# A change to a kernel

A Trainium2 kernel in Tile for eight cores. Each change is traced through the code before it is run; then its result is given, and at the end why.

## The inputs

From the reference program:

~~~python
kernel_name = 'mk_prb_d1_jaxref_r4_10e0ce'
~~~

The reference program's inputs, by name, type and shape, before any split over the cores:

~~~text
L0_attn_x: bfloat16 [2, 2048, 256]
L0_attn_W_in: bfloat16 [256, 1024]
L0_attn_conv_w: bfloat16 [512, 4]
L0_attn_conv_b: bfloat16 [512]
L0_attn_W_x: bfloat16 [512, 96]
L0_attn_W_dt: bfloat16 [64, 512]
L0_attn_b_dt: bfloat16 [512]
L0_attn_A_log: bfloat16 [512, 16]
L0_attn_D: bfloat16 [512]
L0_attn_W_out: bfloat16 [512, 256]
L0_ffn_ln1_g: bfloat16 [256]
L0_ffn_ln1_b: bfloat16 [256]
L0_ffn_ln2_g: bfloat16 [256]
L0_ffn_ln2_b: bfloat16 [256]
L0_ffn_wq: bfloat16 [256, 256]
L0_ffn_bq: bfloat16 [256]
L0_ffn_wk: bfloat16 [256, 256]
L0_ffn_bk: bfloat16 [256]
L0_ffn_wv: bfloat16 [256, 256]
L0_ffn_bv: bfloat16 [256]
L0_ffn_wo: bfloat16 [256, 256]
L0_ffn_bo: bfloat16 [256]
L0_ffn_gate_w: bfloat16 [256, 8]
L0_ffn_gate_b: bfloat16 [8]
L0_ffn_w1: bfloat16 [8, 256, 1024]
L0_ffn_b1: bfloat16 [8, 1024]
L0_ffn_w2: bfloat16 [8, 1024, 256]
L0_ffn_b2: bfloat16 [8, 256]
~~~

## The kernel

This version passes the check below. Parts that the changes do not touch are left out, as marked.

~~~python
from contextlib import ExitStack
import concourse.bass as bass
from concourse import mybir
from concourse.kernels.custom_comms import collective
from concourse.kernels.custom_comms.operand import DstId, remote_transfer
from concourse.kernels.custom_comms.subchip_allgather import NODE, plan
from concourse.libnrt import PhysicalAddress
ACT = mybir.ActivationFunctionType
ALU = mybir.AluOpType
AX = mybir.AxisListType
BF = mybir.dt.bfloat16
F32 = mybir.dt.float32
I32 = mybir.dt.int32
I16 = mybir.dt.int16
U32 = mybir.dt.uint32
EPS = 1e-5
ALPHA2 = 3.75 * 3.75
QUADS = [[0, 1, 2, 3], [4, 5, 6, 7]]
NBLK = 11
def input_shard_spec():
    return {
        "L0_attn_x": ("core_a", None, None),
        "L0_attn_W_dt": (None, ("core_b", "hbm")),
        "L0_attn_b_dt": (("core_b", "hbm"),),
        "L0_attn_A_log": (("core_b", "hbm"), None),
        "L0_attn_D": (("core_b", "hbm"),),
    }
def kernel(tc, ins, outs):
    nc = tc.nc
    P = {k.replace("L0_attn_", "a_").replace("L0_ffn_", "f_"): v for k, v in ins.items()}
    V, S, G, T, SY = nc.vector, nc.scalar, nc.gpsimd, nc.tensor, nc.sync
    with ExitStack() as es:
        p0 = es.enter_context(tc.tile_pool(name="p0", bufs=1))
        att = es.enter_context(tc.tile_pool(name="att", bufs=1))
        ps = es.enter_context(tc.tile_pool(name="ps", bufs=1, space=bass.MemoryType.PSUM))
        mb = es.enter_context(tc.tile_pool(name="mb", bufs=1))
        st_es = ExitStack()
        st = st_es.enter_context(tc.tile_pool(name="st", bufs=1))
        def SP(nm):
            return ps.tile([128, 2, 512], F32, name=nm, tag="S", bufs=2)
        def MP(shape, dt=F32, nm="m"):
            return ps.tile(shape, dt, name=nm, tag="m", bufs=1)
        def YP(shape, dt=F32, nm="y"):
            return ps.tile(shape, dt, name=nm, tag="y", bufs=2)
        def quad_exchange(out, src_of):
            same = plan(4, 0) == plan(4, 1)
            with tc.collective(replica_groups=[list(range(8))], shared_outs=[out], sems=2) as tcc:
                passed = tcc.remote_sem_update_broadcast(tcc.sems[1]).ins
                for arm in tc.SwitchCoreId([mybir.EngineType.Pool], n=NODE if same else 4 * NODE):
                    me = plan(4, arm.node_id_4 & 1)[arm.pa.phys]
                    transfers = []
                    for d, w in enumerate(me.writes):
                        pa = PhysicalAddress.from_phys(w.dst)
                        transfers.append(remote_transfer(dst_ids=[DstId(rid=pa.rid, pnc=pa.pnc)], dma_engine_mask=w.engines,
                                                         remote_sem=tcc.sems[0].sem, src=src_of(d), dst=out[:, me.rank, :]))
                    tcc.remote_dma_fused(transfers)
                tcc.wait_inc(tcc.sems[0], 16, acquire=[out])
                tcc.wait_inc(tcc.sems[1], passed.remote_sem_inc(), acquire=[out])
        ET = mybir.EngineType
# ... lines 60 to 62 left out
        def wload(nm, src, pool, eng, n):
            t = pool.tile([128, 2, n], BF, name=nm)
            eng.dma_start(out=t[:], in_=src.rearrange("(k p) f -> p k f", p=128))
            return t
        def vecload(nm, src, n, eng, pool=p0):
            tb = pool.tile([128, n], BF, name=nm + "b")
            eng.dma_start(out=tb[:], in_=src[:].rearrange("(k p) -> p k", p=128))
            tf = pool.tile([128, n], F32, name=nm)
            return tb, tf
        wq = wload("wq", P["f_wq"][:, :], st, S, 256)
        wk = wload("wk", P["f_wk"][:, :], st, S, 256)
        c4 = SY.partition_id() % 4
        xo = p0.tile([128, 4, 256], BF, name="xo")
        SY.dma_start(out=xo[:], in_=x[0, bass.ds(c4 * 512, 512), :].rearrange("(t p) f -> p t f", p=128))
        xh = st.tile([3, 256], BF, name="xh")
        SY.dma_start(out=xh[:], in_=x[0, bass.ds((c4 * 512 + 2045) % 2048, 3), :])
        win = wload("win", P["a_W_in"][:, :], st, SY, 1024)
        cwb = st.tile([128, 2048], BF, name="cwb")
        SY.dma_start(out=cwb[:], in_=P["a_conv_w"][:, :].rearrange("c j -> (c j)").unsqueeze(0).to_broadcast([128, 2048]))
        g1b, g1 = vecload("g1", P["f_ln1_g"], 2, S)
        b1b, b1v = vecload("b1v", P["f_ln1_b"], 2, S)
        bq_pad = p0.tile([128, 4], BF, name="bq_pad")
# ... lines 85 to 88 left out
        wx = st.tile([128, 4, 96], BF, name="wx")
        S.dma_start(out=wx[:], in_=P["a_W_x"][:, :].rearrange("(k p) f -> p k f", p=128))
        wv = wload("wv", P["f_wv"][:, :], st, SY, 256)
        bv_bc = p0.tile([128, 256], BF, name="bv_bc")
        SY.dma_start(out=bv_bc[:], in_=P["f_bv"][:].unsqueeze(0).to_broadcast([128, 256]))
        wdt = st.tile([64, 128], BF, name="wdt")
        SY.dma_start(out=wdt[:], in_=P["a_W_dt"][:, :])
        Dv_b, Dv = vecload("Dv", P["a_D"], 1, SY)
        bdt_b, bdt = vecload("bdt", P["a_b_dt"], 1, SY)
        alog_b = p0.tile([128, 16], BF, name="alog_b")
        SY.dma_start(out=alog_b[:], in_=P["a_A_log"][:, :])
        bo_bc = p0.tile([128, 256], BF, name="bo_bc")
        SY.dma_start(out=bo_bc[:], in_=P["f_bo"][:].unsqueeze(0).to_broadcast([128, 256]))
        wout = p0.tile([128, 4, 256], BF, name="wout")
        wo_pad = p0.tile([128, 4, 256], BF, name="wo_pad")
        gb_bc = p0.tile([128, 8], BF, name="gb_bc")
        gwb = p0.tile([128, 2, 8], BF, name="gwb")
        b1e = p0.tile([128, 1024], BF, name="b1e")
        b2e = p0.tile([128, 256], BF, name="b2e")
        ident = p0.tile([128, 128], BF, name="ident")
        identf = p0.tile([128, 128], F32, name="identf")
        onesf = p0.tile([128, 128], F32, name="onesf")
        onesb = p0.tile([128, 128], BF, name="onesb")
        V.memset(onesb[:], 1.0)
        V.memset(onesf[:], 1.0)
        G.affine_select(out=ident[:], in_=onesb[:], compare_op=ALU.is_equal, fill=0.0, base=0, pattern=[[-1, 128]], channel_multiplier=1)
        epst = p0.tile([128, 1], F32, name="epst")
        V.memset(epst[:], EPS)
        tiny = p0.tile([128, 1], F32, name="tiny")
        V.memset(tiny[:], 1e-6)
        jk = p0.tile([128, 1], F32, name="jk")
        S.activation(jk[:], epst[:], ACT.Sqrt)
        av0 = ps.tile([128, 2, 256], F32, name="av0")
        V.memset(av0[:], 0.0)
        wqp = st.tile([128, 2, 4, 128], BF, name="wqp")
        wkp = st.tile([128, 2, 4, 128], BF, name="wkp")
        V.memset(wqp[:], 0.0)
        V.memset(wkp[:], 0.0)
        hm = st.tile([3, 4], F32, name="hm")
        hmo = st.tile([3, 1], F32, name="hmo")
        aux1 = p0.tile([128, 1], F32, name="aux1")
        bmask = st.tile([128, 128], BF, name="bmask")
        self4 = p0.tile([128, 4], F32, name="self4")
        bsum4 = p0.tile([128, 4], BF, name="bsum4")
        xnh = st.tile([128, 256], BF, name="xnh")
# ... lines 134 to 143 left out
        pg4 = G.partition_id() % 4
        G.tensor_copy(hmo[:], hm[:, bass.ds(pg4, 1)])
        wu = ps.tile([128, 2, 128], F32, name="wu", tag="y", bufs=2)
        for i in range(60):
            T.matmul(wu[:, i % 2, :], lhsT=ident[:], rhs=ident[:], start=True, stop=True)
        stt = st.tile([128, 21, 6], F32, name="stt")
        mv = p0.tile([128, 21, 2], F32, name="mv")
        sq2 = st.tile([128, 2, 5], F32, name="sq2")
        rr = p0.tile([128, 2, 5], F32, name="rr")
        nn = p0.tile([128, 2, 5], F32, name="nn")
        G.memset(mv[:, 20, :], 1.0)
        def ln_stats(t, src):
            V.bn_stats(out=stt[:, t, :], in_=src)
            V.bn_aggr(out=mv[:, t, :], in_=stt[:, t, :])
        eps2 = p0.tile([128, 1], F32, name="eps2")
        V.memset(eps2[:], EPS * EPS)
        def rstd(sl):
            S.activation(sq2[:, 0, :], mv[:, sl, 1], ACT.Sqrt, bias=epst[:])
            S.activation(sq2[:, 1, :], mv[:, sl, 1], ACT.Sqrt, bias=eps2[:], scale=1.0 + EPS)
            V.reciprocal(rr[:], sq2[:])
            V.scalar_tensor_tensor(nn[:], mv[:, sl, 0].unsqueeze(1).to_broadcast([128, 2, 5]), -1.0, rr[:], ALU.mult, ALU.mult)
        OWN = slice(16, 21)
# ... lines 166 to 171 left out
        V.bn_stats(out=stt[0:3, 20, :], in_=xh[:])
        for t in range(4):
            V.bn_aggr(out=mv[:, 16 + t, :], in_=stt[:, 16 + t, :])
        V.bn_aggr(out=mv[0:3, 20, :], in_=stt[0:3, 20, :])
# ... lines 176 to 178 left out
        wkg = st.tile([128, 2, 512], BF, name="wkg")
        for k in range(2):
            V.tensor_scalar(wkg[:, k, :], wkp[:, k].rearrange("p g c -> p (g c)"), g1[:, k:k + 1], None, ALU.mult)
        wc = [st.tile([128, 2, 512], BF, name=f"wc{j}") for j in range(4)]
        def wcmul(j, eng):
            cwj = cwb[:].rearrange("p (c j) -> p j c", j=4)[:, j, :]
            eng.tensor_tensor(wc[j][:], win[:, :, 0:512], cwj.unsqueeze(1).to_broadcast([128, 2, 512]), ALU.mult)
        qbias = p0.tile([128, 4], F32, name="qbias")
# ... lines 187 to 193 left out
        mblk = st.tile([128, 4, 128], BF, name="mblk")
        def bank_bf(tile):
            return tile[:].rearrange("p a b -> p (a b)").bitcast(BF)[:, 0:1024].rearrange("p (k n) -> p k n", k=2)
        hnTo = st.tile([128, 2, 512], BF, name="hnTo")
        xnTo = st.tile([128, 2, 515], BF, name="xnTo")
        tp = bank_bf(SP("tp"))
        hn = st.tile([128, 4, 256], BF, name="hn")
# ... lines 201 to 207 left out
        kbias = p0.tile([128, 4], F32, name="kbias")
# ... lines 209 to 214 left out
        xn = st.tile([128, 4, 256], BF, name="xn")
# ... lines 216 to 222 left out
        kv0m = st.tile([128, 1600], BF, name="kv0m")
        k13m = st.tile([128, 1536], BF, name="k13m")
        kv0 = att.tile([128, 4, 1600], BF, name="kv0")
        k13 = att.tile([128, 4, 1536], BF, name="k13")
        vm = kv0m[:, 512:1600].rearrange("p (t h c) -> p t h c", t=4, h=16)
        G.memset(vm[:, :, :, 0:1], 1.0)
        def qk_mm(w, g, tile):
            for k in range(2):
                T.matmul(tile, lhsT=w[:, k, g, :], rhs=hnTo[:, k, :], start=(k == 0), stop=(k == 1))
# ... lines 232 to 241 left out
        def kslice(g, kt):
            if g == 0:
                return kv0[:, kt // 4, 128 * (kt % 4):128 * (kt % 4) + 128]
            return k13[:, kt // 4, 512 * (g - 1) + 128 * (kt % 4):512 * (g - 1) + 128 * (kt % 4) + 128]
        def vslice(h, kt):
            c = 512 + 272 * (kt % 4) + 17 * h
            return kv0[:, kt // 4, c:c + 17]
        cvh = st.tile([128, 4], F32, name="cvh")
        V.tensor_copy(cvb[:], cvb_b[:])
        V.tensor_scalar(cvh[:], cvb[:], 0.5, None, ALU.mult)
        wxh = st.tile([128, 4, 96], BF, name="wxh")
        V.tensor_scalar(wxh[:], wx[:], 0.5, None, ALU.mult)
        qT0 = st.tile([128, 4, 512], BF, name="qT0")
        qT = [att.tile([128, 512], BF, name=f"qTa{g}") for g in range(4)]
        tq = st.tile([128, 4, 512], BF, name="tq")
        xso = st.tile([128, 4, 512], BF, name="xso")
        reso = st.tile([128, 4, 512], BF, name="reso")
        G.tensor_copy(identf[:], ident[:])
        cp2 = {}
        def conv_own_tokens(c):
            cp2[c] = YP([128, 512], nm="cps")
            cps = cp2[c][:]
            i = 0
            for j in (2, 3, 0, 1):
                for k in range(2):
                    T.matmul(cps, lhsT=wc[j][:, k, 128 * c:128 * c + 128], rhs=xnTo[:, k, j:j + 512], start=(i == 0), stop=(i == 7))
                    i += 1
        def silu_own_tokens(c):
            cps = cp2[c][:]
            t_ = st.tile([128, 512], BF, name="sit", bufs=2)
            S.activation(t_[:], cps, ACT.Tanh, scale=0.5, bias=cvh[:, c:c + 1])
            V.tensor_scalar(t_[:], t_[:], 1.0, None, ALU.add)
            V.scalar_tensor_tensor(xso[:, c, :], cps, cvb[:, c:c + 1], t_[:], ALU.add, ALU.mult)
        def res_own_tokens(c):
            rp_ = YP([128, 512], nm="rps")
            for k in range(2):
                T.matmul(rp_[:], lhsT=win[:, k, 512 + 128 * c:640 + 128 * c], rhs=xnTo[:, k, 3:515], start=(k == 0), stop=(k == 1))
            yield
            t_ = st.tile([128, 512], BF, name="sit", bufs=2)
            S.activation(t_[:], rp_[:], ACT.Tanh, scale=0.5)
            yield
            V.tensor_scalar(t_[:], t_[:], 1.0, None, ALU.add)
            V.tensor_tensor(reso[:, c, :], rp_[:], t_[:], ALU.mult)
        def qvar(g):
            qm = YP([128, 512], nm="qm")
            T.matmul(qm[:], lhsT=mblk[:, g, :], rhs=qT0[:, g, :], start=True, stop=True)
            V.tensor_tensor(tq[:, g, :], qm[:], qT0[:, g, :], ALU.mult)
        def place_aux(sqt, g, tile_of):
            npad = st.tile([128, 4, 4, 32], BF, name="npad", tag="npad", bufs=4) if tile_of is None else tile_of
            G.memset(npad[:], 0.0)
            V.tensor_scalar(npad[:, :, :, 0], sqt[:, :, 4 * g:4 * g + 4], -1.0, None, ALU.mult)
            pp = MP([128, 512], nm="pp")
            for t in range(4):
                T.matmul(pp[:, 128 * t:128 * t + 128], lhsT=npad[:, t].rearrange("p j c -> p (j c)"), rhs=ident[:], start=True, stop=True)
            V.tensor_tensor(qT[g][:], pp[:], qT0[:, g, :], ALU.add)
        xd_d = nc.dram_tensor("xd_d", [96, 512], BF)
        xg_d = nc.dram_tensor("xg_d", [4, 96, 512], BF)
        oT = att.tile([128, 4, 512], BF, name="oT")
        rlall = p0.tile([128, 4, 16], F32, name="rlall")
        pend = []
        qbd = [att.tile([128, 4, 256], BF, name=f"qbd{i}") for i in range(2)]
        for t_ in qbd:
            G.memset(t_[:], 0.0)
        def spread(s, g):
            for j in range(4):
                V.tensor_copy(qbd[g % 2][32 * j:32 * j + 32, j, :], qT[g][32 * j:32 * j + 32, 256 * s:256 * s + 256])
        def unit_s(s, g, kp):
            out = []
            for pr in range(2):
                sp = SP("sps")
                for i in range(2):
                    T.matmul(sp[:, i, :], lhsT=kslice(g, 2 * kp + i), rhs=qbd[g % 2][:, 2 * pr:2 * pr + 2, :].rearrange("p a t -> p (a t)"), start=True, stop=True)
                pe = att.tile([128, 2, 512], BF, name="pe", bufs=4)
                S.activation(pe[:], sp[:], ACT.Exp)
                out.append(pe)
            pend.append((s, g, kp, out))
            if kp == 2 and (s, g) != (1, 3):
                spread(*((s, g + 1) if g < 3 else (1, 0)))
        def unit_av():
            s, g, kp, pt = pend.pop(0)
            av = av0[:, g % 2, :]
            for i in range(2):
                for j in range(4):
                    T.matmul(av[32 * j:32 * j + 17, :], lhsT=vslice(4 * g + j, 2 * kp + i), rhs=pt[j // 2][:, i, 256 * (j % 2):256 * (j % 2) + 256], start=(kp == 0 and i == 0), stop=(kp == 7 and i == 1))
            if kp == 7:
                norms.append(norm_steps(s, g, av))
        norms = []
        def norm_steps(s, g, av):
# ... lines 330 to 332 left out
            oraw = att.tile([128, 256], F32, name="oraw", bufs=1)
# ... lines 334 to 341 left out
            rpad = att.tile([128, 2, 4, 32], F32, name="rpad", bufs=1)
# ... lines 343 to 350 left out
        g2b, g2 = vecload("g2", P["f_ln2_g"], 2, SY)
        b2b, b2v = vecload("b2v", P["f_ln2_b"], 2, SY)
        xnb = p0.tile([128, 4, 256], F32, name="xnb")
        utri = p0.tile([128, 128], BF, name="utri")
        nhalf = p0.tile([128, 2], F32, name="nhalf")
        gw2 = p0.tile([128, 2, 8], F32, name="gw2")
        gconst = p0.tile([128, 8], F32, name="gconst")
        iota8 = p0.tile([128, 8], F32, name="iota8")
        iotan = p0.tile([128, 512], I16, name="iotan")
        iotab = p0.tile([128, NBLK], F32, name="iotab")
        iotap = p0.tile([128, NBLK], F32, name="iotap")
        ohz = p0.tile([128, 4, 128], BF, name="ohz")
        def own_residual():
            for t in range(4):
                V.tensor_scalar(xnb[:, t, :], xo[:, t, :], mv[:, 16 + t, 0:1], rr[:, 0, t:t + 1], ALU.subtract, ALU.mult)
            G.tensor_tensor(xnb[:], xnb[:], bo_bc[:].unsqueeze(1).to_broadcast([128, 4, 256]), ALU.add)
        def late_constants():
# ... lines 368 to 383 left out
            gwf = st.tile([128, 2, 8], F32, name="gwf")
            b2bc = st.tile([128, 2, 128], F32, name="b2bc")
# ... lines 386 to 426 left out
        sq = st.tile([128, 4, 16], F32, name="sq")
# ... lines 428 to 449 left out
        unit_av()
        xdp = MP([96, 512])
        for c in range(4):
            T.matmul(xdp[:], lhsT=wxh[:, c, :], rhs=xso[:, c, :], start=(c == 0), stop=(c == 3))
        xd = st.tile([96, 512], BF, name="xd")
        V.tensor_copy(xd[:], xdp[:])
        SY.dma_start(out=xd_d[:, :], in_=xd[:])
        xs = p0.tile([128, 4, 512], BF, name="xs")
        sres = p0.tile([128, 4, 512], BF, name="sres")
        collective(tc, "AllGather", ALU.bypass, QUADS, [xd_d[:, :]], [xg_d[:, :, :]])
        quad_exchange(xs[:], lambda d: xso[:, d, :])
        for d_, s_ in ((Dv, Dv_b), (bdt, bdt_b)):
            V.tensor_copy(d_[:], s_[:])
        Dvh = p0.tile([128, 1], F32, name="Dvh")
        V.tensor_scalar(Dvh[:], Dv[:], 0.5, None, ALU.mult)
        An = p0.tile([128, 16], F32, name="An")
        S.activation(An[:], alog_b[:], ACT.Exp)
        V.tensor_scalar(An[:], An[:], -1.0, None, ALU.mult)
        for _ in late_constants():
            pass
        m1.close()
        dt = p0.tile([128, 2048], F32, name="dt")
        dtx = p0.tile([128, 2048], BF, name="dtx")
        def dt_front():
            dtr = st.tile([64, 4, 512], BF, name="dtr")
            SY.dma_start(out=dtr[:], in_=xg_d[:, 0:64, :].rearrange("r p t -> p r t"))
            for q in range(4):
                dps = YP([128, 512], nm="dps")
                T.matmul(dps[:], lhsT=wdt[:], rhs=dtr[:, q, :], start=True, stop=True)
                if q % 2:
                    yield
                    S.activation(dt[:, 512 * q - 512:512 * q], dprev[:], ACT.Softplus, bias=bdt[:])
                    S.activation(dt[:, 512 * q:512 * q + 512], dps[:], ACT.Softplus, bias=bdt[:])
                dprev = dps
        def dtx_half(cp):
            V.scalar_tensor_tensor(dtx[:, 1024 * cp:1024 * cp + 1024], dt[:, 1024 * cp:1024 * cp + 1024], 0.5, xs[:, 2 * cp:2 * cp + 2, :].rearrange("p a t -> p (a t)"), ALU.mult, ALU.mult)
        carry = p0.tile([128, 16], F32, name="carry")
        ypt = {}
        MB = {}
        def m_l(c, n):
            bct = [mb.tile([128, 1024], BF, name=f"bc{b}", bufs=(2, 3)[b]) for b in range(2)]
            MB[(c, n)] = bct
            for b in range(2):
                SY.dma_start(out=bct[b][:].rearrange("p (r t) -> p r t", r=2), in_=xg_d[2 * c:2 * c + 2, 64 + 16 * b + n, :].unsqueeze(0).to_broadcast([128, 2, 512]))
        def m_a(c, n):
            sl = slice(1024 * c, 1024 * c + 1024)
            bct = MB[(c, n)]
            dA = mb.tile([128, 1024], F32, name="dA", bufs=2)
            S.activation(dA[:], dt[:, sl], ACT.Exp, scale=An[:, n:n + 1])
            dB = mb.tile([128, 1024], BF, name="dB", bufs=2)
            G.tensor_tensor(dB[:], dtx[:, sl], bct[0][:], ALU.mult)
            MB[(c, n)] = (bct, dA, dB)
        def m_b(c, n):
            bct, dA, dB = MB[(c, n)]
            hh = mb.tile([128, 1024], BF, name="hh", bufs=2)
            V.tensor_tensor_scan(hh[:], dA[:], dB[:], 0.0 if c == 0 else carry[:, n:n + 1], ALU.mult, ALU.add)
            if c < 1:
                G.tensor_copy(carry[:, n:n + 1], hh[:, 1023:1024])
            hc = mb.tile([128, 1024], BF, name="hc", bufs=3)
            (G if n % 4 == 3 else V).tensor_tensor(hc[:], hh[:], bct[1][:], ALU.mult)
            MB[(c, n)] = hc
        def m_c(c, n):
            if n == 0:
                ypt[c] = [YP([128, 512], nm="yps") for _ in range(2)]
            hc = MB.pop((c, n))
            for h in range(2):
                T.matmul(ypt[c][h][:], lhsT=ident[:], rhs=hc[:, 512 * h:512 * h + 512], start=(n == 0), stop=(n == 15))
            if n == 15:
                for h in range(2):
                    q = 2 * c + h
                    yt = mb.tile([128, 512], BF, name="yt", tag="yt", bufs=1)
                    V.scalar_tensor_tensor(yt[:], xs[:, q, :], Dvh[:], ypt[c][h][:], ALU.mult, ALU.add)
                    V.scalar_tensor_tensor(sres[:, q, :], yt[:], 0.5, sres[:, q, :], ALU.mult, ALU.mult)
        ACC = [xnb[:, 2 * s:2 * s + 2, :] for s in range(2)]
        D = {}
        def TP(s, shape, dt=F32, nm="tpm"):
            if s == 0:
                return MP(shape, dt, nm=nm)
            return ps.tile(shape, dt, name=nm, tag="S", bufs=2)
        def warm(s, n):
            if s == 1:
                for _ in range(n):
                    T.matmul(av0[:, 0, :], lhsT=ident[:], rhs=oT[:, 0, 0:256], start=True, stop=True)
        def pre(s):
            x1 = mm.tile([128, 2, 256], F32, name="x1", bufs=1)
            z = mm.tile([128, 2, 256], F32, name="z", bufs=1)
            zT = mm.tile([128, 2, 256], F32, name="zT", bufs=1)
            sto = mm.tile([128, 2, 6], F32, name="sto")
            mvo = mm.tile([128, 2, 2], F32, name="mvo")
            op = TP(s, [128, 2, 256], nm="op")
            for t in range(2):
                for g in range(4):
                    T.matmul(op[:, t, :], lhsT=oT[:, g, 256 * s + 128 * t:256 * s + 128 * t + 128], rhs=wo_pad[:, g, :], start=(g == 0), stop=(g == 3))
            yield 1
            V.tensor_tensor(x1[:], op[:], xnb[:, 2 * s:2 * s + 2, :], ALU.add)
            for t in range(2):
                V.bn_stats(out=sto[:, t, :], in_=x1[:, t, :])
                V.bn_aggr(out=mvo[:, t, :], in_=sto[:, t, :])
            warm(s, 16)
            r2 = mm.tile([128, 2], F32, name="r2")
            V.tensor_scalar(r2[:], mvo[:, :, 1], EPS, None, ALU.add)
            G.tensor_tensor(r2[:], r2[:], nhalf[:], ALU.pow)
            for _ in range(4):
                yield
            for t in range(2):
                V.tensor_scalar(z[:, t, :], x1[:, t, :], mvo[:, t, 0:1], r2[:, t:t + 1], ALU.subtract, ALU.mult)
                G.tensor_copy(zb[:, 2 * s + t, :], z[:, t, :])
            for _ in range(3):
                yield
            ztp = TP(s, [128, 2, 256], nm="ztp")
            for t in range(2):
                for k in range(2):
                    T.transpose(ztp[:, k, 128 * t:128 * t + 128], z[:, t, 128 * k:128 * k + 128], identf[:])
            warm(s, 4)
            yield 1
            V.tensor_copy(zT[:], ztp[:])
            xr = ACC[s]
            G.tensor_tensor(xr, x1[:], xo[:, 2 * s:2 * s + 2, :], ALU.add)
            for _ in range(3):
                yield
            lgp = TP(s, [128, 2, 8], nm="lgp")
            for t in range(2):
                for k in range(2):
                    T.matmul(lgp[:, t, :], lhsT=zT[:, k, 128 * t:128 * t + 128], rhs=gw2[:, k, :], start=(k == 0), stop=(k == 1))
            warm(s, 8)
            yield 1
            lg = mm.tile([128, 2, 8], F32, name="lg")
            V.tensor_tensor(lg[:], lgp[:], gconst[:].unsqueeze(1).to_broadcast([128, 2, 8]), ALU.add)
            mx8 = mm.tile([128, 2, 8], F32, name="mx8")
            ix8 = mm.tile([128, 2, 8], U32, name="ix8")
            for t in range(2):
                V.max(out=mx8[:, t, :], in_=lg[:, t, :])
                V.max_index(out=ix8[:, t, :], in_max=mx8[:, t, :], in_values=lg[:, t, :])
            idxf = mm.tile([128, 2], F32, name="idxf")
            V.tensor_copy(idxf[:], ix8[:, :, 0])
            oh = ohz[:, 2 * s:2 * s + 2, 0:8]
            V.tensor_tensor(oh, iota8[:].unsqueeze(1).to_broadcast([128, 2, 8]), idxf[:].unsqueeze(2).to_broadcast([128, 2, 8]), ALU.is_equal)
            yield
        def route():
            rkp = TP(1, [128, 5, 8], nm="rkp")
            for t in range(4):
                for u in range(t):
                    T.matmul(rkp[:, t, :], lhsT=onesb[:], rhs=ohz[:, u, 0:8], start=(u == 0), stop=False)
                T.matmul(rkp[:, t, :], lhsT=utri[:], rhs=ohz[:, t, 0:8], start=(t == 0), stop=True)
            for u in range(4):
                T.matmul(rkp[:, 4, :], lhsT=onesb[:], rhs=ohz[:, u, 0:8], start=(u == 0), stop=(u == 3))
            warm(1, 20)
            rk = mm.tile([128, 5, 8], F32, name="rk")
            V.tensor_copy(rk[:], rkp[:])
            ni = mm.tile([128, 8], I32, name="ni")
            V.tensor_scalar(ni[:], rk[:, 4, :], 127.0, None, ALU.add)
            V.tensor_single_scalar(ni[:], ni[:], 7, ALU.arith_shift_right)
            nb = mm.tile([128, 8], F32, name="nb")
            V.tensor_copy(nb[:], ni[:])
            ex = mm.tile([128, 8], F32, name="ex")
            V.tensor_tensor_scan(ex[:], onesf[:, 0:8], nb[:], 0.0, ALU.mult, ALU.add)
            V.tensor_tensor(ex[:], ex[:], nb[:], ALU.subtract)
            pa = mm.tile([128, 4, 8], F32, name="pa")
            V.scalar_tensor_tensor(pa[:], ex[:].unsqueeze(1).to_broadcast([128, 4, 8]), 128.0, rk[:, 0:4, :], ALU.mult, ALU.add)
            V.tensor_tensor(pa[:], pa[:], ohz[:, :, 0:8], ALU.mult)
            pos = mm.tile([128, 3, 4], F32, name="pos")
            V.tensor_reduce(pos[:, 0, :], pa[:], AX.X, ALU.add)
            for c in range(1, 3):
                V.tensor_scalar(pos[:, c, :], pos[:, 0, :], -512.0 * c, None, ALU.add)
            cmp = mm.tile([128, NBLK, 8], F32, name="cmp")
            V.tensor_tensor(cmp[:], iotab[:].unsqueeze(2).to_broadcast([128, NBLK, 8]), ex[:].unsqueeze(1).to_broadcast([128, NBLK, 8]), ALU.is_ge)
            eb = mm.tile([128, NBLK], F32, name="eb")
            V.tensor_reduce(eb[:], cmp[:], AX.X, ALU.add)
            V.tensor_scalar(eb[:], eb[:], -1.0, None, ALU.add)
            ebi = mm.tile([128, NBLK], I32, name="ebi")
            V.tensor_copy(ebi[:], eb[:])
            eoh = mm.tile([128, NBLK], BF, name="eoh")
            V.tensor_scalar(eoh[:], eb[:], iotap[:, 0:1], None, ALU.is_equal)
            _, ereg = nc.values_load_multi_w_load_instructions(ebi[0:1, 0:NBLK], engines=[ET.PE], min_val=0, max_val=7)
            bp = MP([128, 8, NBLK], nm="bp")
            for f in range(8):
                T.matmul(bp[:, f, :], lhsT=b1e[:, 128 * f:128 * f + 128], rhs=eoh[:], start=True, stop=True)
            blkb = mm.tile([128, 8, NBLK], F32, name="blkb")
            V.tensor_copy(blkb[:], bp[:])
            XT = mm.tile([128, 2, 128 * NBLK], BF, name="XT")
            for c in range(3):
                w = min(512, 128 * NBLK - 512 * c)
                pds = [att.tile([128, 2, 512], BF, name="pd", tag="pe", bufs=4) for _ in range(2)]
                for t in range(4):
                    V.tensor_scalar(pds[t // 2][:, t % 2, 0:w], iotan[:, 0:w], pos[:, c, t:t + 1], None, ALU.is_equal)
                xp = SP("xp")
                for k in range(2):
                    for t in range(4):
                        T.matmul(xp[:, k, 0:w], lhsT=zb[:, t, 128 * k:128 * k + 128], rhs=pds[t // 2][:, t % 2, 0:w], start=(t == 0), stop=(t == 3))
                for k in range(2):
                    S.activation(XT[:, k, 512 * c:512 * c + w], xp[:, k, 0:w], ACT.Identity, scale=g2[:, k:k + 1], bias=b2v[:, k:k + 1])
            D[0] = (ereg, blkb, XT, pos)
        def places():
            ereg, blkb, XT, pos = D[0]
            dg = mm.tile([128, 4, 128], F32, name="dg", tag="zT", bufs=1)
            for t in range(4):
                G.tensor_scalar(dg[:, t, :], identf[:], pos[:, 0, t:t + 1], 1.0, ALU.mult, ALU.mult)
            pbp = YP([128, 512], nm="pbp")
            ohp = YP([128, 512], nm="ohp")
            for t in range(4):
                T.matmul(pbp[:, 128 * t:128 * t + 128], lhsT=onesf[:], rhs=dg[:, t, :], start=True, stop=True)
                T.matmul(ohp[:, 128 * t:128 * t + 128], lhsT=ohz[:, t, :], rhs=ident[:], start=True, stop=True)
            posb = mm.tile([128, 512], F32, name="posb", tag="z", bufs=1)
            S.activation(posb[:], pbp[:], ACT.Copy)
            S.activation(OUT["ohT"][:], ohp[:], ACT.Copy)
            D[1] = posb
        def place_rows(q):
            V.tensor_scalar(OUT["PT"][q], D[1][:], iotap[:, q:q + 1], None, ALU.is_equal)
        def moe():
            ereg, blkb, XT, pos = D[0]
            ysb = OUT["ysb"]
            def up(b):
                mp = SP("mp")
                for f in range(8):
                    for k in range(2):
                        T.matmul(mp[:, f // 4, 128 * (f % 4):128 * (f % 4) + 128], lhsT=w1[:, bass.ds(ereg[b], 1), k, 128 * f:128 * f + 128].rearrange("p a f -> p (a f)"), rhs=XT[:, k, 128 * b:128 * b + 128], start=(k == 0), stop=(k == 1))
                mid = mb.tile([128, 8, 128], BF, name="mid", tag="hh", bufs=2)
                V.tensor_tensor(mid[:], mp[:].rearrange("p h (f c) -> p (h f) c", f=4), blkb[:, :, b].unsqueeze(2).to_broadcast([128, 8, 128]), ALU.add)
                S.activation(mid[:], mid[:], ACT.Relu)
                return mid
            def down(b, mid):
                yp = YP([128, 256], nm="ypy")
                for f in range(8):
                    T.matmul(yp[:], lhsT=mid[:, f, :], rhs=w2[:, bass.ds(ereg[b], 1), f, :].rearrange("p a f -> p (a f)"), start=(f == 0), stop=(f == 7))
                V.tensor_copy(ysb[:, b, :], yp[:])
            prev = None
            for b in range(NBLK + 1):
                cur = up(b) if b < NBLK else None
                if b == 0:
                    places()
                if prev is not None:
                    down(b - 1, prev)
                    place_rows(b - 1)
                prev = cur
        def finish(t):
            ohT, ysb, PT = OUT["ohT"], OUT["ysb"], OUT["PT"]
            tsl = slice(128 * t, 128 * t + 128)
            fp = TP(1, [128, 256], nm="fp")
            for c in range(4):
                T.matmul(fp[:], lhsT=yo[:, c, tsl], rhs=wout[:, c, :], start=(c == 0), stop=False)
            T.matmul(fp[:], lhsT=ohT[:, tsl], rhs=b2e[:], start=False, stop=False)
            for q in range(NBLK):
                T.matmul(fp[:], lhsT=PT[q][:, tsl], rhs=ysb[:, q, :], start=False, stop=(q == NBLK - 1))
            oo = mm.tile([128, 256], BF, name="oo", bufs=2)
            V.tensor_tensor(oo[:], fp[:], ACC[t // 2][:, t % 2, :], ALU.add)
            ev = evs[t]
            with tc.collective(replica_groups=[list(range(8))], shared_outs=[ev], sems=1) as cc:
                (recv,) = cc.sems
                cc.remote_dma_broadcast_einops(ev, oo[:], remote_sem=recv, repeat="R p f -> S p R f")
                cc.wait_inc(recv, 16, acquire=[ev])
            SY.dma_start(out=outs[0][:, :, :].rearrange("b (c t p) f -> t p (b c) f", c=4, t=4)[t], in_=ev)
        def redo_with_max():
            own_residual()
            for g in range(4):
                for j in range(4):
                    V.memset(qT[g][32 * j:32 * j + 1, :], 0.0)
            for g in range(4):
                mx = mm.tile([128, 4, 4], F32, name="mx", bufs=2)
                for sl in range(2):
                    spread(sl, g)
                    for j in range(4):
                        for t in range(2):
                            mr = mm.tile([128, 4], F32, name="mr", bufs=2)
                            for r in range(4):
                                sp = MP([128, 512], nm="mxp")
                                T.matmul(sp[:], lhsT=qbd[g % 2][:, j, 128 * t:128 * t + 128], rhs=kv0[:, r, 0:512] if g == 0 else k13[:, r, 512 * g - 512:512 * g], start=True, stop=True)
                                V.tensor_reduce(mr[:, r:r + 1], sp[:], AX.X, ALU.max)
                            V.tensor_reduce(mx[:, 2 * sl + t, j:j + 1], mr[:], AX.X, ALU.max)
                npad = att.tile([128, 4, 4, 32], BF, name="npadm", tag="pe", bufs=4)
                G.memset(npad[:], 0.0)
                V.tensor_scalar(npad[:, :, :, 0], mx[:], -1.0, None, ALU.mult)
                pp = MP([128, 512], nm="ppm")
                for t in range(4):
                    T.matmul(pp[:, 128 * t:128 * t + 128], lhsT=npad[:, t].rearrange("p j c -> p (j c)"), rhs=ident[:], start=True, stop=True)
                V.tensor_tensor(qT[g][:], pp[:], qT[g][:], ALU.add)
            spread(0, 0)
            for u in range(64):
                unit_s(*units[u])
                unit_av()
                if norms:
                    for _ in norms.pop(0):
                        pass
        def front():
            for q in range(4):
                yield from res_own_tokens(q)
            quad_exchange(sres[:], lambda d: reso[:, d, :])
            yield
            yield from dt_front()
            dtx_half(0)
            yield
            dtx_half(1)
            yield
            ready.append(1)
        ready = []
        mu = [(c, n) for c in range(2) for n in range(16)]
        mi = [0]
        def mstep():
            i = mi[0]
            if i < 32:
                m_l(*mu[i])
            if 1 <= i < 33:
                m_a(*mu[i - 1])
            if 2 <= i < 34:
                m_b(*mu[i - 2])
            if 4 <= i < 36:
                m_c(*mu[i - 4])
            mi[0] += 1
        fr = front()
        tail = None
        m0 = None
        s0 = None
        started = []
        held = {"n": None, "s": None}
        END = object()
        wl = None
        def pump():
            nonlocal s0
            did = False
            if norms and not held["s"]:
                did = True
                held["n"] = next(norms[0], END)
                if held["n"] is END:
                    norms.pop(0)
                    held["n"] = None
            if s0 is not None and not held["n"]:
                did = True
                held["s"] = next(s0, END)
                if held["s"] is END:
                    s0, held["s"] = None, None
            return did
        m2 = ExitStack()
        m2.enter_context(tc.manual_schedule(engines={ET.DVE, ET.Activation, ET.PE}))
        for u in range(4, 64):
# ... lines 783 to 786 left out
            for _ in range(2):
                if fr is not None and next(fr, END) is END:
                    fr = None
                    st_es.close()
                    wp = es.enter_context(tc.tile_pool(name="wp", bufs=1))
                    mm = es.enter_context(tc.tile_pool(name="mm", bufs=1))
                    w1 = wp.tile([128, 8, 2, 1024], BF, name="w1")
                    w2 = wp.tile([128, 8, 8, 256], BF, name="w2")
                    wl = list(range(8))
                    zb = mm.tile([128, 4, 256], BF, name="zb")
            if wl and u % 2 and u > 16:
                e = wl.pop(0)
                SY.dma_start(out=w1[:, e], in_=P["f_w1"][e].rearrange("(k p) f -> p k f", p=128))
                SY.dma_start(out=w2[:, e], in_=P["f_w2"][e].rearrange("(k p) f -> p k f", p=128))
            if ready and m0 is None:
                m0 = u
            if m0 is not None and mi[0] < 36 * (u - m0 + 1) / (65 - m0):
                mstep()
            if u >= 34 and not norms and not started:
                started.append(1)
                s0 = pre(0)
            unit_av()
            pump()
        unit_av()
        m2.close()
        while pump():
            pass
        while mi[0] < 36:
            mstep()
        yo = dt[:, 0:1024].bitcast(BF).rearrange("p (c t) -> p c t", c=4)
        quad_exchange(yo, lambda d: sres[:, d, :])
        OUT = {"ohT": mm.tile([128, 512], BF, name="ohT"), "ysb": mm.tile([128, NBLK, 256], BF, name="ysb")}
        pt4 = [mb.tile([128, 4, 512], BF, name="PTa", tag="dA", bufs=2) for _ in range(2)]
        pt2 = [mb.tile([128, 2, 512], BF, name="PTb", tag="hc", bufs=3) for _ in range(2)]
        OUT["PT"] = [pt4[q // 4][:, q % 4, :] for q in range(8)] + [pt2[(q - 8) // 2][:, q % 2, :] for q in range(8, NBLK)]
        for _ in pre(1):
            pass
        rng = mm.tile([128, 64], F32, name="rng")
        rlf = rlall[:].rearrange("p t h -> p (t h)")
        V.tensor_scalar(rng[:], rlf, 2.0 ** -80, None, ALU.is_ge)
        V.scalar_tensor_tensor(rng[:], rlf, 2.0 ** 80, rng[:], ALU.is_le, ALU.mult)
        cnt = mm.tile([128, 1], F32, name="cnt")
        V.tensor_reduce(cnt[:], rng[:], AX.X, ALU.add)
        cntp = MP([128, 1], nm="cntp")
        T.matmul(cntp[:], lhsT=onesf[:], rhs=cnt[:], start=True, stop=True)
        bad = mm.tile([128, 1], I32, name="bad")
        V.tensor_scalar(bad[:], cntp[:], 128.0 * 64 - 0.5, None, ALU.is_lt)
        route()
        moe()
        badr = nc.values_load(bad[0:1, 0:1], min_val=0, max_val=1)
        with tc.If(badr > 0):
            redo_with_max()
            for sl in range(2):
                for _ in pre(sl):
                    pass
            route()
            moe()
        evs = [xs[:].rearrange("p a t -> p (a t)").rearrange("p (r f) -> p r f", r=8), dtx[:].rearrange("p (r f) -> p r f", r=8),
               dt[:, 1024:2048].bitcast(BF).rearrange("p (r f) -> p r f", r=8), sres[:].rearrange("p a t -> p (a t)").rearrange("p (r f) -> p r f", r=8)]
        for t in range(4):
            finish(t)
~~~

## The check

Each version is built for the chip and then run in the instruction-level simulator with its race detector on. The run must end, and the outputs must be finite and agree with the reference within bounds. A version can fail by a data race, a semaphore race, a deadlock, NaN or inf, wrong values, a read of memory that it has not written, or a refusal by the build. The simulator fills memory that was never written with NaN and refuses most reads of bytes that still belong to an earlier tile. Tile gives a tile its slot at its first write; tiles of one tag take their slots in the order in which the code first writes them, while other ready work may be reordered; a deadlock over slots is found when the kernel is built. The race detector takes semaphore waits and drains, with what follows from them, as order. Queue order serves between TensorE's matmuls and transposes, except in the row-tile case below; on another engine it does not order a compute instruction's write after an earlier compute instruction's read, whatever the distance. It also counts as data races, when nothing orders them, two engines on one PSUM bank and 32-partition quadrant, reads included; two matmuls from different row tiles of one tiling mode into one bank and quadrant; and two Pool instructions in which different Q7 cores both read or both write the same 16 partitions, the cores being counted from each operand's start partition. A wait on an engine's compute instruction covers its earlier compute instructions. Most reads of SBUF or PSUM bytes last written under another tensor's name are refused, padding included.

## Change 1, to the kernel above

~~~diff
--- before.py
+++ after.py
@@ -16,6 +16,7 @@
 EPS = 1e-5
 ALPHA2 = 3.75 * 3.75
 QUADS = [[0, 1, 2, 3], [4, 5, 6, 7]]
+NFIX = 9
 NBLK = 11
 def input_shard_spec():
     return {
@@ -585,6 +586,7 @@
             oh = ohz[:, 2 * s:2 * s + 2, 0:8]
             V.tensor_tensor(oh, iota8[:].unsqueeze(1).to_broadcast([128, 2, 8]), idxf[:].unsqueeze(2).to_broadcast([128, 2, 8]), ALU.is_equal)
             yield
+        CH = ((0, 512), (512, 512), (1024, 128), (1152, 256))
         def route():
             rkp = TP(1, [128, 5, 8], nm="rkp")
             for t in range(4):
@@ -604,13 +606,6 @@
             ex = mm.tile([128, 8], F32, name="ex")
             V.tensor_tensor_scan(ex[:], onesf[:, 0:8], nb[:], 0.0, ALU.mult, ALU.add)
             V.tensor_tensor(ex[:], ex[:], nb[:], ALU.subtract)
-            pa = mm.tile([128, 4, 8], F32, name="pa")
-            V.scalar_tensor_tensor(pa[:], ex[:].unsqueeze(1).to_broadcast([128, 4, 8]), 128.0, rk[:, 0:4, :], ALU.mult, ALU.add)
-            V.tensor_tensor(pa[:], pa[:], ohz[:, :, 0:8], ALU.mult)
-            pos = mm.tile([128, 3, 4], F32, name="pos")
-            V.tensor_reduce(pos[:, 0, :], pa[:], AX.X, ALU.add)
-            for c in range(1, 3):
-                V.tensor_scalar(pos[:, c, :], pos[:, 0, :], -512.0 * c, None, ALU.add)
             cmp = mm.tile([128, NBLK, 8], F32, name="cmp")
             V.tensor_tensor(cmp[:], iotab[:].unsqueeze(2).to_broadcast([128, NBLK, 8]), ex[:].unsqueeze(1).to_broadcast([128, NBLK, 8]), ALU.is_ge)
             eb = mm.tile([128, NBLK], F32, name="eb")
@@ -621,48 +616,95 @@
             eoh = mm.tile([128, NBLK], BF, name="eoh")
             V.tensor_scalar(eoh[:], eb[:], iotap[:, 0:1], None, ALU.is_equal)
             _, ereg = nc.values_load_multi_w_load_instructions(ebi[0:1, 0:NBLK], engines=[ET.PE], min_val=0, max_val=7)
+            pa = mm.tile([128, 4, 8], F32, name="pa")
+            V.scalar_tensor_tensor(pa[:], ex[:].unsqueeze(1).to_broadcast([128, 4, 8]), 128.0, rk[:, 0:4, :], ALU.mult, ALU.add)
+            V.tensor_tensor(pa[:], pa[:], ohz[:, :, 0:8], ALU.mult)
+            pos = OUT["pos"]
+            V.tensor_reduce(pos[:, 0, :], pa[:], AX.X, ALU.add)
+            for c in range(1, 4):
+                V.tensor_scalar(pos[:, c, :], pos[:, 0, :], -float(CH[c][0]), None, ALU.add)
             bp = MP([128, 8, NBLK], nm="bp")
             for f in range(8):
                 T.matmul(bp[:, f, :], lhsT=b1e[:, 128 * f:128 * f + 128], rhs=eoh[:], start=True, stop=True)
-            blkb = mm.tile([128, 8, NBLK], F32, name="blkb")
+            blkb = OUT["blkb"]
             V.tensor_copy(blkb[:], bp[:])
-            XT = mm.tile([128, 2, 128 * NBLK], BF, name="XT")
-            for c in range(3):
-                w = min(512, 128 * NBLK - 512 * c)
-                pds = [att.tile([128, 2, 512], BF, name="pd", tag="pe", bufs=4) for _ in range(2)]
+            XT = OUT["XT"]
+            D[0] = (ereg, blkb, XT, pos)
+            over = mm.tile([128, 1], F32, name="over")
+            V.tensor_tensor(over[:], ex[:, 7:8], nb[:, 7:8], ALU.add)
+            D[4] = over
+        def select(c):
+            o, w = CH[c]
+            pos = D[0][3]
+            pds = [att.tile([128, 2, w], BF, name="pd", tag="pe", bufs=4) for _ in range(2)]
+            for t in range(4):
+                V.tensor_scalar(pds[t // 2][:, t % 2, :], iotan[:, 0:w], pos[:, c, t:t + 1], None, ALU.is_equal)
+            return pds
+        def gather_mm(dst, k, pds, t, w):
+            T.matmul(dst, lhsT=zb[:, t, 128 * k:128 * k + 128], rhs=pds[t // 2][:, t % 2, 0:w], start=(t == 0), stop=(t == 3))
+        def gather_out(k, c, src):
+            o, w = CH[c]
+            S.activation(D[0][2][:, k, o:o + w], src, ACT.Identity, scale=g2[:, k:k + 1], bias=b2v[:, k:k + 1])
+        def gather(c):
+            o, w = CH[c]
+            pds = select(c)
+            xp = SP("xp")
+            for k in range(2):
                 for t in range(4):
-                    V.tensor_scalar(pds[t // 2][:, t % 2, 0:w], iotan[:, 0:w], pos[:, c, t:t + 1], None, ALU.is_equal)
-                xp = SP("xp")
-                for k in range(2):
-                    for t in range(4):
-                        T.matmul(xp[:, k, 0:w], lhsT=zb[:, t, 128 * k:128 * k + 128], rhs=pds[t // 2][:, t % 2, 0:w], start=(t == 0), stop=(t == 3))
-                for k in range(2):
-                    S.activation(XT[:, k, 512 * c:512 * c + w], xp[:, k, 0:w], ACT.Identity, scale=g2[:, k:k + 1], bias=b2v[:, k:k + 1])
-            D[0] = (ereg, blkb, XT, pos)
-        def places():
-            ereg, blkb, XT, pos = D[0]
+                    gather_mm(xp[:, k, 0:w], k, pds, t, w)
+            for k in range(2):
+                gather_out(k, c, xp[:, k, 0:w])
+        def side_groups():
+            groups = []
+            pos = D[0][3]
             dg = mm.tile([128, 4, 128], F32, name="dg", tag="zT", bufs=1)
             for t in range(4):
                 G.tensor_scalar(dg[:, t, :], identf[:], pos[:, 0, t:t + 1], 1.0, ALU.mult, ALU.mult)
-            pbp = YP([128, 512], nm="pbp")
-            ohp = YP([128, 512], nm="ohp")
-            for t in range(4):
-                T.matmul(pbp[:, 128 * t:128 * t + 128], lhsT=onesf[:], rhs=dg[:, t, :], start=True, stop=True)
-                T.matmul(ohp[:, 128 * t:128 * t + 128], lhsT=ohz[:, t, :], rhs=ident[:], start=True, stop=True)
             posb = mm.tile([128, 512], F32, name="posb", tag="z", bufs=1)
-            S.activation(posb[:], pbp[:], ACT.Copy)
-            S.activation(OUT["ohT"][:], ohp[:], ACT.Copy)
             D[1] = posb
+            pds1 = select(1)
+            hold = {}
+            def new(nm):
+                def f():
+                    hold["t"] = MP([128, 512], nm=nm)
+                return f
+            for k in range(2):
+                groups.append((new("xpk"), [lambda t=t, k=k: gather_mm(hold["t"][:], k, pds1, t, 512) for t in range(4)], lambda k=k: gather_out(k, 1, hold["t"][:])))
+            groups.append((new("pbp"), [lambda t=t: T.matmul(hold["t"][:, 128 * t:128 * t + 128], lhsT=onesf[:], rhs=dg[:, t, :], start=True, stop=True) for t in range(4)], lambda: S.activation(posb[:], hold["t"][:], ACT.Copy)))
+            groups.append((new("ohp"), [lambda t=t: T.matmul(hold["t"][:, 128 * t:128 * t + 128], lhsT=ohz[:, t, :], rhs=ident[:], start=True, stop=True) for t in range(4)], lambda: S.activation(OUT["ohT"][:], hold["t"][:], ACT.Copy)))
+            def c2_new():
+                hold["p2"] = select(2)
+                hold["t"] = MP([128, 512], nm="xp2")
+            def c2_out():
+                for k in range(2):
+                    gather_out(k, 2, hold["t"][:, 128 * k:128 * k + 128])
+            groups.append((c2_new, [lambda t=t, k=k: gather_mm(hold["t"][:, 128 * k:128 * k + 128], k, hold["p2"], t, 128) for k in range(2) for t in range(4)], c2_out))
+            for sl in range(2):
+                def wmm(sl, t, c):
+                    tt = 2 * sl + t
+                    T.matmul(hold["t"][:, 256 * t:256 * t + 256], lhsT=yo[:, c, 128 * tt:128 * tt + 128], rhs=wout[:, c, :], start=(c == 0), stop=(c == 3))
+                groups.append((new("yw"), [lambda sl=sl, t=t, c=c: wmm(sl, t, c) for t in range(2) for c in range(4)],
+                               lambda sl=sl: V.tensor_tensor(ACC[sl], hold["t"][:].rearrange("p (t f) -> p t f", t=2), ACC[sl], ALU.add)))
+            return groups
         def place_rows(q):
             V.tensor_scalar(OUT["PT"][q], D[1][:], iotap[:, q:q + 1], None, ALU.is_equal)
-        def moe():
+        def moe(blocks, groups):
             ereg, blkb, XT, pos = D[0]
             ysb = OUT["ysb"]
+            rows = list(range(NBLK)) if groups else []
             def up(b):
                 mp = SP("mp")
-                for f in range(8):
-                    for k in range(2):
-                        T.matmul(mp[:, f // 4, 128 * (f % 4):128 * (f % 4) + 128], lhsT=w1[:, bass.ds(ereg[b], 1), k, 128 * f:128 * f + 128].rearrange("p a f -> p (a f)"), rhs=XT[:, k, 128 * b:128 * b + 128], start=(k == 0), stop=(k == 1))
+                alloc, mms, evac = groups.pop(0) if groups else (None, [], None)
+                mms = list(mms)
+                if alloc:
+                    alloc()
+                for i in range(16):
+                    f, k = i // 2, i % 2
+                    T.matmul(mp[:, f // 4, 128 * (f % 4):128 * (f % 4) + 128], lhsT=w1[:, bass.ds(ereg[b], 1), k, 128 * f:128 * f + 128].rearrange("p a f -> p (a f)"), rhs=XT[:, k, 128 * b:128 * b + 128], start=(k == 0), stop=(k == 1))
+                    if k and mms:
+                        mms.pop(0)()
+                if evac:
+                    evac()
                 mid = mb.tile([128, 8, 128], BF, name="mid", tag="hh", bufs=2)
                 V.tensor_tensor(mid[:], mp[:].rearrange("p h (f c) -> p (h f) c", f=4), blkb[:, :, b].unsqueeze(2).to_broadcast([128, 8, 128]), ALU.add)
                 S.activation(mid[:], mid[:], ACT.Relu)
@@ -673,21 +715,21 @@
                     T.matmul(yp[:], lhsT=mid[:, f, :], rhs=w2[:, bass.ds(ereg[b], 1), f, :].rearrange("p a f -> p (a f)"), start=(f == 0), stop=(f == 7))
                 V.tensor_copy(ysb[:, b, :], yp[:])
             prev = None
-            for b in range(NBLK + 1):
-                cur = up(b) if b < NBLK else None
-                if b == 0:
-                    places()
+            for i, b in enumerate(blocks):
+                cur = up(b)
                 if prev is not None:
-                    down(b - 1, prev)
-                    place_rows(b - 1)
-                prev = cur
+                    down(*prev)
+                if i >= 3:
+                    for _ in range(3):
+                        if rows:
+                            place_rows(rows.pop(0))
+                prev = (b, cur)
+            down(*prev)
         def finish(t):
             ohT, ysb, PT = OUT["ohT"], OUT["ysb"], OUT["PT"]
             tsl = slice(128 * t, 128 * t + 128)
             fp = TP(1, [128, 256], nm="fp")
-            for c in range(4):
-                T.matmul(fp[:], lhsT=yo[:, c, tsl], rhs=wout[:, c, :], start=(c == 0), stop=False)
-            T.matmul(fp[:], lhsT=ohT[:, tsl], rhs=b2e[:], start=False, stop=False)
+            T.matmul(fp[:], lhsT=ohT[:, tsl], rhs=b2e[:], start=True, stop=False)
             for q in range(NBLK):
                 T.matmul(fp[:], lhsT=PT[q][:, tsl], rhs=ysb[:, q, :], start=False, stop=(q == NBLK - 1))
             oo = mm.tile([128, 256], BF, name="oo", bufs=2)
@@ -800,7 +842,7 @@
                 SY.dma_start(out=w2[:, e], in_=P["f_w2"][e].rearrange("(k p) f -> p k f", p=128))
             if ready and m0 is None:
                 m0 = u
-            if m0 is not None and mi[0] < 36 * (u - m0 + 1) / (65 - m0):
+            if m0 is not None and mi[0] < 36 * (u - m0 + 1) / (62 - m0):
                 mstep()
             if u >= 34 and not norms and not started:
                 started.append(1)
@@ -815,7 +857,8 @@
             mstep()
         yo = dt[:, 0:1024].bitcast(BF).rearrange("p (c t) -> p c t", c=4)
         quad_exchange(yo, lambda d: sres[:, d, :])
-        OUT = {"ohT": mm.tile([128, 512], BF, name="ohT"), "ysb": mm.tile([128, NBLK, 256], BF, name="ysb")}
+        OUT = {"ohT": mm.tile([128, 512], BF, name="ohT"), "ysb": mm.tile([128, NBLK, 256], BF, name="ysb"),
+               "pos": mm.tile([128, 4, 4], F32, name="pos"), "blkb": mm.tile([128, 8, NBLK], F32, name="blkb"), "XT": mm.tile([128, 2, 128 * NBLK], BF, name="XT")}
         pt4 = [mb.tile([128, 4, 512], BF, name="PTa", tag="dA", bufs=2) for _ in range(2)]
         pt2 = [mb.tile([128, 2, 512], BF, name="PTb", tag="hc", bufs=3) for _ in range(2)]
         OUT["PT"] = [pt4[q // 4][:, q % 4, :] for q in range(8)] + [pt2[(q - 8) // 2][:, q % 2, :] for q in range(8, NBLK)]
@@ -831,16 +874,30 @@
         T.matmul(cntp[:], lhsT=onesf[:], rhs=cnt[:], start=True, stop=True)
         bad = mm.tile([128, 1], I32, name="bad")
         V.tensor_scalar(bad[:], cntp[:], 128.0 * 64 - 0.5, None, ALU.is_lt)
+        G.memset(OUT["ysb"][:, NFIX:NBLK, :], 0.0)
         route()
-        moe()
+        gather(0)
+        extra = mm.tile([128, 1], I32, name="extra")
+        V.tensor_scalar(extra[:], D[4][:], float(NFIX) + 0.5, None, ALU.is_gt)
+        V.tensor_tensor(extra[:], extra[:], bad[:], ALU.max)
+        moe(range(NFIX), side_groups())
+        extrar = nc.values_load(extra[0:1, 0:1], min_val=0, max_val=1)
         badr = nc.values_load(bad[0:1, 0:1], min_val=0, max_val=1)
-        with tc.If(badr > 0):
-            redo_with_max()
-            for sl in range(2):
-                for _ in pre(sl):
-                    pass
-            route()
-            moe()
+        with tc.If(extrar > 0):
+            with tc.If(badr > 0) as again:
+                redo_with_max()
+                for sl in range(2):
+                    for _ in pre(sl):
+                        pass
+                keep = dict(D)
+                route()
+                gather(0)
+                gather(3)
+                moe(range(NBLK), side_groups())
+                D.update(keep)
+            with again.Else():
+                gather(3)
+                moe(range(NFIX, NBLK), [])
         evs = [xs[:].rearrange("p a t -> p (a t)").rearrange("p (r f) -> p r f", r=8), dtx[:].rearrange("p (r f) -> p r f", r=8),
                dt[:, 1024:2048].bitcast(BF).rearrange("p (r f) -> p r f", r=8), sres[:].rearrange("p a t -> p (a t)").rearrange("p (r f) -> p r f", r=8)]
         for t in range(4):
~~~

### Trace

1. Hunks in order.
 - `NFIX = 9` is a new constant. `CH` gives chunks (offset, width) (0,512), (512,512), (1024,128), (1152,256).
 - `route` moves `pa`/`pos` behind the register load, takes `pos`, `blkb`, `XT` from `OUT`, and adds `over` as `D[4]`. The gather loop leaves `route`.
 - `select`, `gather_mm`, `gather_out`, `gather` are new (tags "pe", "S").
 - `side_groups` builds seven groups on PSUM tag "m" (one slot), with `dg` (tag "zT") and `posb` (tag "z").
 - `moe(blocks, groups)` interleaves the groups and places three rows per trip from i = 3.
 - `finish` drops the `wout` matmuls.
 - Pacing divisor 65 becomes 62.
 - `OUT` gains three tiles. `ysb` blocks 9 and 10 are zeroed, `extra` is added, and the If becomes nested with an Else.

2. Chunk coverage. Widths 512+512+128+256 sum to 1408 = 128 * `NBLK`. Block b reads `XT[:, k, 128*b:...]`: blocks 0-3 need chunk 0, 4-7 chunk 1, 8 chunk 2, 9-10 chunk 3. `gather(0)` runs before `moe`. Is chunk 1 written before block 4? Groups 0 and 1 do `gather_out(k, 1, ...)` for k = 0 and 1 during `up(0)` and `up(1)`. Group 4 writes chunk 2 during `up(4)`, after that trip's matmuls, four trips ahead of `up(8)`. Every XT byte read in blocks 0-8 has a writer under the same name.

3. Loops over groups. `up` pops one group per block: 0 xpk k=0, 1 xpk k=1, 2 pbp, 3 ohp, 4 xp2, 5 and 6 yw, none for 7 and 8. `if k and mms` gives eight openings per block; the lists hold 4, 4, 4, 4, 8, 8, 8. No matmul is left behind before `evac()`. The late binding `hold["t"]` is read when called, after the group's own `alloc()`. `wmm` is rebound on the second trip, but it takes `sl` as an argument and each lambda freezes it, so both versions act alike.

4. Does one group's `start` wipe another's bits? The Trainium skill's PSUM page says that a first matmul clears the written bits of its whole 2 KiB bank over its quadrants. `mp` lies in "S" banks and the side tile in the "m" bank, so interleaving does not mix them. In xp2, k = 0 finishes its four before k = 1 starts, and data survives a clear. In yw, t = 0 finishes c = 0..3 before t = 1. pbp and ohp accumulate nothing. In `mp`, each f completes k = 0, 1 before any other start; a side matmul comes after k = 1. The sums hold.

5. Slots. "m" has one slot: `cntp`, `bp`, then the groups, each evacuated in code order before the next is first written. Between groups only "S" and "y" tiles appear. "pe" has four: `gather(0)` takes two and `select(1)` two. `select(2)` comes at block 4 and reuses those of `gather(0)`, whose matmuls depend on nothing later. In `gather(3)`, the oldest holders are finished too. `dg` takes "zT" after `pre(1)`'s transposes are consumed; `posb` takes "z" after `z` was read. No cycle shows.

6. `posb` is written at block 2; `place_rows` starts at i = 3. Trips 3, 4, 5 place 0-8, trip 6 places 9 and 10, so all 11 are done by i = 6 of 0..8. The PT slots on "dA" and "hc" are unchanged.

7. When the If is not taken, `finish` still multiplies `PT[9]`, `PT[10]` by `ysb[:, 9:11]`. Could those be NaN? `G.memset(OUT["ysb"][:, NFIX:NBLK, :], 0.0)` writes them, and PT 9 and 10 were placed. `over` is `ex[7] + nb[7]`, the total number of blocks, at most 11; `is_gt 9.5` is true for 10 or 11. With 9 or fewer, positions stay below 1152 and the rows are zero. XT's tail is then neither written nor read.

8. Else branch: are `ereg` and `pos` the first routing's? `keep = dict(D)` is taken before the second `route()` and `D.update(keep)` restores it, so `D[0]` in the Else is the first set. `pos`, `blkb`, `XT` are shared `OUT` tiles, rewritten only at run time in the other arm. `moe(range(9, 11), [])` has no rows and no groups; it calls `up(9)`, `up(10)`, then both `down`s. PE registers: two sets of 11 were traced before as well, but the first now stays live up to the Else. Is that too many? No printed line or skill page gives a limit that it would pass.

9. Double counting of `wout`. `ACC[sl]` receives yo @ wout once in blocks 5 and 6, and `finish` no longer adds it. In the redo, `own_residual()` rewrites `xnb`, `pre` rebuilds ACC, and the second `side_groups()` adds again: once in either path. `redo_with_max` overwrites `xnb` only after the first adds, which Tile tracks. The add reads one PSUM input and writes fp32 to SBUF, which VectorE may do. The first `fp` matmul is now the `ohT` one, with `start=True`.

10. `yo` is read earlier than before. It is filled by `quad_exchange(yo, ...)`, whose waits carry `acquire=[out]`, and the matmuls take it through Tile's dependencies. `evs[2]` uses `dt[:, 1024:2048]`, the other half, and `evs[3]` uses `sres` only in `finish`, later as before. No wait was removed with the moved matmuls.

11. Order of scalars: `extra` is computed from `over` and `bad`, with int32 results as `bad` had, and is loaded before the If. If `badr` is 1 then `extra` is 1 through the max, so the inner If is reached. `again.Else()` directly follows its If.

12. Pacing: an `mstep` at `mi[0]` = 36 may occur at u = 62; every condition `i < 36` or lower is false, so it only counts on. A shortfall is closed by `while mi[0] < 36`. Relative order of the mu steps is unchanged. Both "y" slots stay with `ypt` as before. norm_steps is partly left out; not all of its tags are visible, and nothing is rested on them.

13. Space: `pos` grows from 48 to 64 bytes; `over` and `extra` are new, 4 bytes each, padded to 32. The rest replaces tiles of equal size, so growth is small.

14. Weighing: no fault was found. The riskiest new access is the unconditional read of `ysb` blocks 9 and 10, closed by the Pool memset; next is the Else arm's use of first-routing registers, closed by `D.update(keep)`. What remains open is the builder's handling of the nested If and the longer-lived registers. The forecast is a pass.

Verdict before the run: it passes the check (chance of passing: 80 in 100).

### Result

The version passed the check.

## Why change 1 passed

A near version deadlocked:

~~~text
concourse.bass_interp.DeadlockException: Deadlock detected!
Tile pos_8858 (needed by I-8859, InstTensorReduce from kernel.py::623) is waiting for a slot of tag 'pos' (without tag= or offset=, a tile's tag is its name) of pool 'mm' (bufs=1); all of that tag's slots are held by pos_5883.
Tile blkb_8872 (needed by I-8873, InstTensorCopy from kernel.py::630) is waiting for a slot of tag 'blkb' (without tag= or offset=, a tile's tag is its name) of pool 'mm' (bufs=1); all of that tag's slots are held by blkb_5897.
If the tiles on a line above must be live at the same time, raise bufs= for their tag or give some of them another tag.
[cut]
~~~

From that version to this one:

~~~diff
--- before.py
+++ after.py
@@ -620,5 +620,5 @@
             V.scalar_tensor_tensor(pa[:], ex[:].unsqueeze(1).to_broadcast([128, 4, 8]), 128.0, rk[:, 0:4, :], ALU.mult, ALU.add)
             V.tensor_tensor(pa[:], pa[:], ohz[:, :, 0:8], ALU.mult)
-            pos = mm.tile([128, 4, 4], F32, name="pos")
+            pos = OUT["pos"]
             V.tensor_reduce(pos[:, 0, :], pa[:], AX.X, ALU.add)
             for c in range(1, 4):
@@ -627,7 +627,7 @@
             for f in range(8):
                 T.matmul(bp[:, f, :], lhsT=b1e[:, 128 * f:128 * f + 128], rhs=eoh[:], start=True, stop=True)
-            blkb = mm.tile([128, 8, NBLK], F32, name="blkb")
+            blkb = OUT["blkb"]
             V.tensor_copy(blkb[:], bp[:])
-            XT = mm.tile([128, 2, 128 * NBLK], BF, name="XT")
+            XT = OUT["XT"]
             D[0] = (ereg, blkb, XT, pos)
             over = mm.tile([128, 1], F32, name="over")
@@ -858,5 +858,6 @@
         yo = dt[:, 0:1024].bitcast(BF).rearrange("p (c t) -> p c t", c=4)
         quad_exchange(yo, lambda d: sres[:, d, :])
-        OUT = {"ohT": mm.tile([128, 512], BF, name="ohT"), "ysb": mm.tile([128, NBLK, 256], BF, name="ysb")}
+        OUT = {"ohT": mm.tile([128, 512], BF, name="ohT"), "ysb": mm.tile([128, NBLK, 256], BF, name="ysb"),
+               "pos": mm.tile([128, 4, 4], F32, name="pos"), "blkb": mm.tile([128, 8, NBLK], F32, name="blkb"), "XT": mm.tile([128, 2, 128 * NBLK], BF, name="XT")}
         pt4 = [mb.tile([128, 4, 512], BF, name="PTa", tag="dA", bufs=2) for _ in range(2)]
         pt2 = [mb.tile([128, 2, 512], BF, name="PTb", tag="hc", bufs=3) for _ in range(2)]
~~~

The place that could most easily break is the lifetime of `pos`, `blkb` and `XT` across the two calls of `route()`. The second call, in the inner If, comes while `keep = dict(D)` still holds the first results, and the Else arm, later in code, reads them: `gather(3)` reads `D[0][3]` and writes `D[0][2]`, and `moe(range(NFIX, NBLK), [])` reads `blkb[:, :, b]` and `XT`.

Tile gives tiles of one tag their slots in the order in which the code first writes them, not by which arm runs. In the near version each `route()` made new tiles, tags `pos`, `blkb`, `XT`, in pool `mm` with `bufs=1`. The second `pos` needs the slot of the first, whose release waits for its last reader, in the Else arm, traced after the second write. The message shows this: `pos_8858`, needed by the `InstTensorReduce`, waits for the slot held by `pos_5883`; `blkb_8872` waits on `blkb_5897`. The printed part does not name `XT`.

With `pos = OUT["pos"]`, `blkb = OUT["blkb"]`, `XT = OUT["XT"]` there is one tile each, made once, so the second `route()` rewrites the same tile and needs no slot. The values stay right because only one arm runs: the Else arm finds the first routing's contents. The kernel before the change made tiles in `route()` too, but had no reader of the first set after the second write.

On a chip. No chip run of this version is shown, and a pass in the simulator leaves that open.

The trace in hindsight. The forecast was right. Step 8 decided it: it saw that `pos`, `blkb`, `XT` are "shared `OUT` tiles, rewritten only at run time in the other arm", though it never asked what separate tiles per `route()` would do at build, which is the real risk; step 14 ranks the Pool memset first instead.

The sizes of step 13 are right before padding, 3 * 4 * 4 = 48 and 4 * 4 * 4 = 64 bytes; padded to a multiple of 32, both fill 64, so the slot of `pos` does not grow at all.

The result settles the doubts on the nested If and on the longer-lived `ereg` set at build; whether the run's inputs entered either arm is not shown.

To carry over. When a branch recomputes tiles that the other arm still reads from the first computation, made before the If, check each such tag's `bufs`: the first tile keeps its slot until the If ends, through both arms, so the tile must be made once and rewritten, or have a slot per live copy.
